# A change to a kernel

A Trainium2 kernel in raw Bass. Each change is traced through the code before it is run; then its result is given, and at the end why.

## The inputs

From the reference program:

~~~python
kernel_name = 'mk_flamingo_gated_d2_seqx_r4_29f782'
~~~

The reference program's inputs, by name, type and shape:

~~~text
x: float32 [8, 256, 256]
ctx_1024: float32 [8, 77, 256]
mask_1x1xSxS2_bk1: bool [1, 1, 256, 77]
g_xattn: float32 [2]
g_ffn: float32 [2]
L0_xattn_Wq: float32 [256, 256]
L0_xattn_bq: float32 [256]
L0_xattn_Wk: float32 [256, 256]
L0_xattn_bk: float32 [256]
L0_xattn_Wv: float32 [256, 256]
L0_xattn_bv: float32 [256]
L0_xattn_Wp: float32 [256, 256]
L0_xattn_bp: float32 [256]
L0_ffn_input_patterns: float32 [2048, 256]
L0_ffn_process_input_weights: float32 [1024, 2048]
L0_ffn_process_values: float32 [1024, 128]
L0_ffn_output_input_weights: float32 [2048, 128]
L0_ffn_output_patterns: float32 [2048, 256]
L1_xattn_Wq: float32 [256, 256]
L1_xattn_bq: float32 [256]
L1_xattn_Wk: float32 [256, 256]
L1_xattn_bk: float32 [256]
L1_xattn_Wv: float32 [256, 256]
L1_xattn_bv: float32 [256]
L1_xattn_Wo: float32 [256, 256]
L1_xattn_bo: float32 [256]
L1_ffn_gate_w: float32 [16, 256]
L1_ffn_Wg: float32 [16, 512, 256]
L1_ffn_Wu: float32 [16, 512, 256]
L1_ffn_Wd: float32 [16, 256, 512]
L1_ffn_Ws_g: float32 [512, 256]
L1_ffn_Ws_u: float32 [512, 256]
L1_ffn_Ws_d: float32 [256, 512]
~~~

## The kernel

This version passes the check below. Parts that the changes do not touch are left out, as marked.

~~~python
from contextlib import ExitStack
import concourse.bass as bass
from concourse import mybir
from concourse.alu_op_type import AluOpType as ALU
ACT = mybir.ActivationFunctionType
AX = mybir.AxisListType.X
F32 = mybir.dt.float32
BF16 = mybir.dt.bfloat16
F32R = mybir.dt.float32r
U16 = mybir.dt.uint16
U8 = mybir.dt.uint8
U32 = mybir.dt.uint32
I32 = mybir.dt.int32
P = 128
B, S, D = 8, 256, 256
T = B * S
DC = D // P
# ... lines 18 to 23 left out
E, F, CAP = 16, 512, 32
FC = F // P
# ... lines 26 to 30 left out
def flamingo_kernel(nc, x_d, ctx_d, gates_d, mask_d, maskT_d, const_d, kone_d,
                    ropeA_d, ropeB_d, attn_d, pat_d, piw_d,
                    pv_d, oiw_d, op_d, gate_d, wg_d, wu_d, wd_d, sg_d, su_d, sd_d, out_d):
    with ExitStack() as ctx:
        def sem(name):
            return ctx.enter_context(nc.semaphore(name))
        starts = {}
        def rounded(name, where, at, cols):
            t = nc.alloc_sbuf_tensor_at(name, [P, cols], F32R, offset=starts[where] + 4 * at)
            return t[:, :]
        def region(name, cols):
            whole = ctx.enter_context(nc.sbuf_tensor(name, [P, cols], F32))
            starts[name] = nc.sbuf_base - 4 * cols
            at = [0]
            def take(n, start=None):
                lo = at[0] if start is None else start
# ... lines 47 to 54 stand in the diff
        qT = xnT_s[:, 0:2 * NG * S].rearrange("p (s g q) -> p s g q", s=2, g=NG)
        qraw = xnT_s[:, 1536:2304].rearrange("p (g q) -> p g q", g=NG)
        qrot = xnT_s[:, 2304:3072].rearrange("p (g q) -> p g q", g=NG)
        pcp = xnT_s[:, 3072:3072 + NP_]
# ... lines 59 to 65 stand in the diff
        pw, digit = cst[:, C_PW:C_DIG], cst[:, C_DIG:C_SEL]
        sel8, iota = cst[:, C_SEL:C_IOTA], cst[:, C_IOTA:C_HM]
        hmask, perm, gates = cst[:, C_HM:C_PERM], cst[:, C_PERM:C_GATE], cst[:, C_GATE:C_END]
        tg = keep(4)
        bn = keep(2 * 6).rearrange("p (t k) -> p t k", k=6)
        mv = keep(2 * 2).rearrange("p (t k) -> p t k", k=2)
        scrap, veps, rstd, mhalf, eps = keep(1), keep(2), keep(2), keep(2), keep(2)
        fbn = keep(2 * 6).rearrange("p (t k) -> p t k", k=6)
        fag = keep(2 * 2).rearrange("p (t k) -> p t k", k=2)
        fmv = keep(T // P * 2).rearrange("p (t k) -> p t k", k=2)
        fveps, frstd = keep(2), keep(T // P)
        ones_b = keep(64).bitcast(BF16)
        tri_b = keep(64).bitcast(BF16)
# ... lines 79 to 84 stand in the diff
        rden, ytmp = tk[:, 0:512], tk[:, 512:1024]
        tied, above, above_lo, eqb = (keep(64).bitcast(BF16) for _ in range(4))
        reached = xnT_s[:, 0:1024].bitcast(BF16).rearrange("p (c n) -> p c n", c=16)
        cntb = keep(4).bitcast(BF16)
        thr, pmax, mx8, mxd, rs8, dsum = (keep(8) for _ in range(6))
        wpad_s = keep(512)
        wpad = wpad_s.rearrange("p (c m) -> p c m", m=32)
        outp = keep(D)
        aggT = keep(8)
        mask_w, maskT_w = keep(2 * 20).bitcast(U32), keep(64).bitcast(U32)
        mask_u, maskT_u = mask_w.bitcast(U8).rearrange("p (t k) -> p t k", t=2), maskT_w.bitcast(U8)
        maskb = keep(80).bitcast(BF16).rearrange("p (t k) -> p t k", t=2)
        maskTb = keep(128).bitcast(BF16)
# ... lines 98 to 104 stand in the diff
        opt = big(16 * D, 0).rearrange("p (c n) -> p c n", c=16)
        kraw = big(NG * KB, 0).rearrange("p (g n) -> p g n", g=NG)
# ... lines 107 to 115 stand in the diff
        PT = vp(H * S, PT_AT).rearrange("p (h q) -> p h q", h=H)
        mpad_s = vp(2 * NG * P)
# ... lines 118 to 124 stand in the diff
        wv = awt[:, 1152:1664].rearrange("p (c m) -> p c m", c=DC)
        wp = awt[:, 1664:2176].rearrange("p (c m) -> p c m", c=DC)
        bv, bp, bq, bk = awt[:, 2176:2432], awt[:, 2432:2688], awt[:, 2688:2691], awt[:, 2691:2694]
        ctxT = att(DC * KB).rearrange("p (c n) -> p c n", c=DC)
        kT = att(NG * KB).rearrange("p (g n) -> p g n", g=NG)
        kbd = att(2 * NG * GH * SK).rearrange("p (s h k) -> p s h k", s=2, k=SK)
        rope = att(2 * S)
        ropeA, ropeB = rope[:, 0:S], rope[:, S:2 * S]
        attnT = att(DC * S).rearrange("p (c q) -> p c q", c=DC)
        kbr = rounded("kbr", "att", PAT_AT, NG * GH * SK).rearrange("p (h k) -> p h k", k=SK)
        pat_s = att(1024 + 368, PAT_AT)
        pat = pat_s[:, 0:1024].rearrange("p (s n) -> p s n", s=2)
        xhi = rounded("xhi", "keep", T // P * D, DC * T).rearrange("p (c t) -> p c t", c=DC)
# ... lines 138 to 149 stand in the diff
        posT = wpad_s[:, 0:256].rearrange("p (t m) -> p t m", t=2)
# ... lines 151 to 167 stand in the diff
        fstat_done, faggr_done, fmv_done, fveps_done, frstd_done = (sem("fstat_done"), sem("faggr_done"), sem("fmv_done"), sem("fveps_done"),
                                                                    sem("frstd_done"))
        stat_done, mv_done, veps_done, rstd_done = sem("stat_done"), sem("mv_done"), sem("veps_done"), sem("rstd_done")
        xn_done, xt_ps, xt_done = sem("xn_done"), sem("xt_ps"), sem("xt_done")
        k_ps, k_raw, k_perm, k_mulA, k_mulB, kT_done = (sem("k_ps"), sem("k_raw"), sem("k_perm"), sem("k_mulA"),
                                                        sem("k_mulB"), sem("kT_done"))
        v_ps, v_done = sem("v_ps"), sem("v_done")
        q_ps, q_raw, q_perm, q_mulA, q_mulB, q_done = (sem("q_ps"), sem("q_raw"), sem("q_perm"), sem("q_mulA"),
                                                       sem("q_mulB"), sem("q_done"))
        qr_done = sem("qr_done")
        kbd_done, rowmax_ps, rowmax_done = sem("kbd_done"), sem("rowmax_ps"), sem("rowmax_done")
        mT_ps, mT_done, score_ps, exp_done, pv_ps = (sem("mT_ps"), sem("mT_done"), sem("score_ps"), sem("exp_done"),
                                                     sem("pv_ps"))
        rden_done, attn_done, proj_ps, bias_done, x_done = (sem("rden_done"), sem("attn_done"), sem("proj_ps"),
                                                            sem("bias_done"), sem("x_done"))
        any_ps, any_done = sem("any_ps"), sem("any_done")
        xlo_done, pat_split = sem("xlo_done"), sem("pat_split")
        phi_done = sem("phi_done")
        ia_ps, ia_done = sem("ia_ps"), [sem(f"ia_done{j}") for j in range(4)]
        tk_step, tk_cnt, tk_tot = sem("tk_step"), sem("tk_cnt"), sem("tk_tot")
        pr_ps, pr_copied, pr_cols, pa_done = sem("pr_ps"), sem("pr_copied"), sem("pr_cols"), sem("pa_done")
        sm_dve, sm_pe, sm_act = sem("sm_dve"), sem("sm_pe"), sem("sm_act")
        agg_ps, agg_done, oa_ps, oa_done = sem("agg_ps"), sem("agg_done"), sem("oa_ps"), sem("oa_done")
        op_ps, op_copied, op_rows, x2_done = sem("op_ps"), sem("op_copied"), sem("op_rows"), sem("x2_done")
        logT_ps, logT_done = sem("logT_ps"), sem("logT_done")
        rt_dve, rt_pe, rt_act = sem("rt_dve"), sem("rt_pe"), sem("rt_act")
        g_done, gw_done, disp_ps, disp_done = sem("g_done"), sem("gw_done"), sem("disp_ps"), sem("disp_done")
        gwt_ps, gwt_done = sem("gwt_ps"), sem("gwt_done")
        gu_ps, gelu_done, h_done, down_ps, down_done = (sem("gu_ps"), sem("gelu_done"), sem("h_done"),
                                                        sem("down_ps"), sem("down_done"))
        comb_ps, y_done = sem("comb_ps"), sem("y_done")
        block = ctx.enter_context(nc.Block())
        def bslice(b):
            return bass.ds(b * S, S)
# ... lines 202 to 217 left out
        def _(sp):
            x_t = x_d.rearrange("(t p) d -> p t d", p=P)
            sp.dma_start(cst[:, 0:C_GATE], const_d).then_inc(const_in, 16)
            sp.dma_start(gates, gates_d).then_inc(const_in, 16)
            sp.dma_start(awt, attn_d[0, :, 0:2694]).then_inc(attn_in, 16)
            sp.dma_start(ctxT, ctx_d).then_inc(attn_in, 16)
            sp.dma_start(x_sb[:, 0:4, :], x_t[:, 0:4, :]).then_inc(x_in, 16)
            for s in range(2):
                sp.dma_start(kbd[GR:P, s, :, :], kone_d).then_inc(kone_in, 16)
            sp.dma_start(x_sb[:, 4:16, :], x_t[:, 4:16, :]).then_inc(x_rest_in, 16)
            sp.dma_start(mask_w, mask_d.rearrange("p t k -> p (t k)")).then_inc(mask_in, 16)
            sp.dma_start(maskT_w, maskT_d).then_inc(mask_in, 16)
            sp.dma_start(ropeA[0:GR, :], ropeA_d).then_inc(mask_in, 16)
            sp.dma_start(ropeB[0:GR, :], ropeB_d).then_inc(mask_in, 16)
            sp.dma_start(piw, piw_d).then_inc(piw_in, 16)
            sp.dma_start(pvt, pv_d).then_inc(piw_in, 16)
            sp.dma_start(oiw, oiw_d).then_inc(piw_in, 16)
            sp.wait_ge(proj_ps, B)
            sp.wait_ge(x_done, B)
            for s in range(2):
                sp.dma_start(pat[:, s], pat_d[s]).then_inc(pat_in[s], 16)
            sp.dma_start(awt, attn_d[1, :, 0:2694]).then_inc(attn_in, 16)
            sp.dma_start(gate, gate_d).then_inc(gate_in, 16)
            with sp.Fori(1, 4) as t:
                for s in range(2):
                    sp.wait_ge(pat_split, t * 2 + (s - 1))
                    sp.dma_start(pat[:, s], pat_d[t * 2 + s]).then_inc(pat_in[s], 16)
# ... lines 245 to 273 stand in the diff
                             x_sb[:, 2 * b:2 * b + 2, :]).then_inc(out_done, 16)
            sp.wait_ge(out_done, 16 * B)
        @block.gpsimd
        def _(pool):
# ... lines 278 to 283 left out
            pool.memset(wpad_s, 0.0).then_inc(cleared, 1)
# ... lines 285 to 309 left out
            def rotary_a(b):
                pool.wait_ge(q_raw, b + 1)
                pool.tensor_tensor(qrot[0:GR], qraw[0:GR], ropeA[0:GR].unsqueeze(1).to_broadcast([GR, NG, S]),
                                   ALU.mult).then_inc(q_mulA, 1)
            pool.wait_ge(cleared, 7)
            for layer in range(2):
# ... lines 316 to 319 left out
                if layer == 1:
                    for j in range(6):
                        g, nh = divmod(j, 2)
                        pool.wait_ge(k_raw, j + 1)
                        pool.tensor_tensor(
                            kT[0:GR, g, 308 * nh:308 * nh + 308].rearrange("p (b k) -> p b k", k=SK),
                            kraw[0:GR, g, 308 * nh:308 * nh + 308].rearrange("p (b k) -> p b k", k=SK),
                            ropeA[0:GR, 0:SK].unsqueeze(1).to_broadcast([GR, 4, SK]), ALU.mult).then_inc(k_mulA, 1)
# ... lines 328 to 344 left out
                    inv_std_second(8 * layer + b, b)
                if layer == 0:
# ... lines 347 to 352 stand in the diff
            act.activation(tg, gates, ACT.Tanh).then_inc(tanh_done, 1)
            def copy_xt(n, out, bank=2):
                act.wait_ge(xt_ps, n + 1)
                act.activation(out, ps[:, bank, :].rearrange("p (c t) -> p c t", c=DC), ACT.Copy
                               ).then_inc(xt_done, 1)
# ... lines 358 to 369 left out
            def round_q(i, s):
                act.wait_ge(q_done, i + 1)
                act.activation(qr[0:GR], qT[0:GR, s], ACT.Copy).then_inc(qr_done, 1)
            for layer in range(2):
# ... lines 374 to 383 left out
                def step(i, b, s, first, last, ahead, layer=layer):
# ... lines 385 to 393 left out
                    for k in range(4):
                        act.wait_ge(score_ps, i * 4 + (k + 1))
                        a = 3 + 2 * (k % 2)
                        act.activation(PT[0:SK, 4 * k:4 * k + 4, :],
                                       ps[0:SK, a:a + 2, :].rearrange("p a (h q) -> p (a h) q", h=2), ACT.Exp
# ... lines 399 to 404 stand in the diff
                with act.Fori(0, B // 2) as t:
                    for j in range(2):
                        b = t * 2 + j
                        copy_xt(b + 8, xhi[:, :, bslice(b)], bank=1 + j)
                with act.Fori(0, 4) as t:
# ... lines 410 to 419 left out
                act.activation(pcp, ps[:, 2:4, :].rearrange("p a n -> p (a n)"), ACT.Copy).then_inc(pr_copied, 1)
# ... lines 421 to 427 left out
                act.activation(outp, ps[:, 5, 0:D], ACT.Copy).then_inc(op_copied, 1)
            def gelu_half(u, f):
# ... lines 430 to 436 stand in the diff
                act.activation(logT, ps[0:E, 7, 0:S], ACT.Copy).then_inc(logT_done, 1)
# ... lines 438 to 445 stand in the diff
                    act.wait_ge(disp_ps, DC * b + c + 1)
                    act.activation(XT[:, :, c, 32 * b:32 * b + 32],
                                   ps[:, lo + c, :].rearrange("p (e s) -> p e s", e=E), ACT.Copy).then_inc(disp_done, 1)
                act.wait_ge(gwt_ps, b + 1)
# ... lines 450 to 471 stand in the diff
            def mm(out, lhsT, rhs, start=True, stop=True):
                return pe.matmul(out, lhsT, rhs, start=start, stop=stop, skip_group_check=True)
            def transpose_xn(n, src, bank=2):
                pe.wait_ge(xn_done, n * 2 + 2)
                for c in range(DC):
                    for t in range(2):
                        at = (c * 2 + t) * P
# ... lines 479 to 498 left out
            for layer in range(2):
# ... lines 500 to 508 left out
                def project_values():
                    for b in range(B):
                        bank = 7 if b % 2 == 0 else 0
# ... lines 512 to 519 left out
                if layer == 1:
# ... lines 521 to 528 left out
                    mm(ps[:, 7, 0:S], ones_b[0:SK, :], seen[0:SK, :]).then_inc(any_ps, 1)
# ... lines 530 to 532 left out
                pe.wait_ge(xt_done, 16 * layer + 1)
# ... lines 534 to 543 left out
                def step(i, b, s, first, last, ahead, layer=layer):
                    n = i + 8 * layer
                    def row_scores(t):
                        for g in range(NG):
                            bank = (3, 4, 5)[g] if t == 0 else (6, 7, 0)[g]
# ... lines 549 to 567 left out
                    for t in range(2):
# ... lines 569 to 572 left out
                        if not last:
                            if t == 0:
                                pe.wait_ge(xt_done, n + 2)
# ... lines 576 to 587 left out
                    def weigh_values(c):
                        bank = 7 if c == 0 else 0
# ... lines 590 to 619 left out
                for b in range(B):
                    pe.wait_ge(xt_done, b + 7)
                    if b >= 2:
                        pe.wait_ge(xlo_done, b - 1)
                    transpose_xn(b + 8, xn[:, b % 2], bank=1 + b % 2)
                pe.wait_ge(xt_done, 2 * B)
                pe.wait_ge(xlo_done, B)
                def four_chunks(t, first):
                    for u in range(4):
                        if u % 2 == 0:
                            pe.wait_ge(pat_split, t * 2 + (u // 2 + 1))
                        at = 256 * (u % 2)
# ... lines 632 to 643 left out
                def top_k(j, chunks):
                    n, base = 8 * chunks, (0, 20, 39)[j]
                    def count(first, more):
                        for half in range(2):
                            pe.wait_ge(tk_cnt, first + half)
# ... lines 649 to 657 left out
                    pe.wait_ge(tk_cnt, base + 18)
                    mm(ps[:, 7, 0:n], ones_b, cntb.unsqueeze(1).to_broadcast([P, chunks, 8]), True, False)
                    pe.wait_ge(tk_cnt, base + 19)
# ... lines 661 to 681 left out
                mm(ps[:, 6, 128:136], onesf[0:8, :], mxd[0:8, :]).then_inc(sm_pe, 1)
                pe.wait_ge(sm_dve, 7)
                mm(ps[:, 6, 136:144], onesf, dsum).then_inc(sm_pe, 1)
# ... lines 685 to 695 left out
                for c in range(16):
                    g = c % 4
                    ins = mm(ps[32 * g:32 * g + 32, 5, 0:D], wpad[:, c, :], opt[:, c, :], c < 4, c >= 12)
                ins.then_inc(op_ps, 1)
                pe.wait_ge(op_copied, 1)
                for b in range(B):
# ... lines 702 to 748 stand in the diff
            shared_half(8)
            shared_half(9)
# ... lines 751 to 757 left out
            for t in range(2):
                ins = pe.transpose(ps[:, 7, P * t:P * t + P], posm[:, P * t:P * t + P], ident)
# ... lines 760 to 766 stand in the diff
                if b == 0:
                    pe.wait_ge(h_done, 2 * B)
                elif b == 1:
                    pe.wait_ge(down_done, B)
                else:
                    pe.wait_ge(disp_done, DC * (b - 1))
# ... lines 773 to 780 left out
                for g in range(4):
                    for t in range(2):
                        at = S * (g % 2) + P * t
                        ins = pe.transpose(ps[:, lo + 2 + g // 2, at:at + P], GW[b % 2][:, t, P * g:P * g + P], ident)
                ins.then_inc(gwt_ps, 1)
            pe.wait_ge(disp_done, DC * B)
            pe.wait_ge(gwt_done, B)
            def four_experts(t, first):
# ... lines 789 to 807 stand in the diff
            for b in range(B):
                if b >= 2:
# ... lines 810 to 816 left out
        def _(dve):
# ... lines 818 to 828 left out
            def normalise(i, b, out):
                dve.wait_ge(rstd_done, i + 1)
                for t in range(2):
                    dve.tensor_scalar(out[:, t, :], x_sb[:, b * 2 + t, :], mv[:, t, 0:1], rstd[:, t:t + 1],
                                      ALU.subtract, ALU.mult).then_inc(xn_done, 1)
# ... lines 834 to 844 left out
            def normalise_second(i, b, out):
                dve.wait_ge(frstd_done, i + 1)
# ... lines 847 to 852 stand in the diff
                                  ps[:, 1, :].rearrange("p (t d) -> p t d", t=2),
                                  bp.unsqueeze(1).to_broadcast([P, 2, D]), ALU.add).then_inc(bias_done, 1)
# ... lines 855 to 859 left out
            def rotary_b(i, b, s):
                dve.wait_ge(q_perm, b + 1)
                dve.tensor_tensor(qT[0:GR, s], ps_all[0:GR, 1:3, :].rearrange("p a n -> p (a n)")[:, 0:NG * S]
                                  .rearrange("p (g q) -> p g q", g=NG),
                                  ropeB[0:GR].unsqueeze(1).to_broadcast([GR, NG, S]), ALU.mult).then_inc(q_mulB, 1)
# ... lines 865 to 867 left out
            for layer in range(2):
# ... lines 869 to 871 left out
                if layer == 0:
                    dve.tensor_scalar(bqs[0:GR], bq[0:GR], -0.25, None, ALU.mult).then_inc(bqs_done, 1)
# ... lines 874 to 885 left out
                if layer == 0:
                    dve.wait_ge(x_rest_in, 16)
                    dve.wait_ge(mask_in, 64)
                    dve.tensor_scalar(maskb[:, :, 0:SK], mask_u[:, :, 0:SK], MASKED, None, ALU.mult).then_inc(prepared, 1)
                    dve.tensor_scalar(maskTb, maskT_u, MASKED, None, ALU.mult).then_inc(prepared, 1)
                    dve.tensor_scalar(seen, maskT_u, -1.0, 1.0, ALU.mult, ALU.add).then_inc(prepared, 1)
# ... lines 892 to 907 left out
                def step(i, b, s, first, last, ahead, layer=layer):
# ... lines 909 to 924 left out
                        normalise(i + 2, b + 2, xn[:, s])
                    if not first:
# ... lines 927 to 932 stand in the diff
                        dve.wait_ge(pv_ps, i * 2 + (c + 1))
                        dve.reciprocal(rd, ps[:, bank, S:2 * S]).then_inc(rden_done, 1)
                        if layer == 0:
                            dve.wait_ge(rden_done, i * 2 + (c + 1))
                        else:
                            dve.wait_ge(rden_done, b * 4 + (2 * B + 2 * c + 1))
                            dve.tensor_tensor(rd, rd, anyv, ALU.mult).then_inc(rden_done, 1)
                            dve.wait_ge(rden_done, b * 4 + (2 * B + 2 * c + 2))
                        dve.tensor_tensor(attnT[:, c, :], ps[:, bank, 0:S], rd, ALU.mult).then_inc(attn_done, 1)
                    if last:
                        add_projection(i, b, layer)
                steps(dve, layer, step)
                dve.wait_ge(x_done, B * (layer + 1))
# ... lines 946 to 961 stand in the diff
                        dve.wait_ge(ia_ps, t * 16 + (8 * s - 8))
                    dve.tensor_copy(phi[:, s], pat[:, s]).then_inc(phi_done, 1)
                    dve.wait_ge(phi_done, t * 2 + (s + 1))
                    dve.tensor_tensor(plo[:, s], pat[:, s], phi[:, s], ALU.subtract).then_inc(pat_split, 1)
# ... lines 966 to 975 left out
                def top_k(j, data, chunks, k, out):
# ... lines 977 to 994 left out
                    def search(keys, tot0):
# ... lines 996 to 998 left out
                        for it in range(DIGITS):
                            dve.scalar_tensor_tensor(out=chunked(level), in0=digit.unsqueeze(2).to_broadcast([P, RADIX, 8]),
                                                     scalar=float(RADIX ** (DIGITS - 1 - it)),
                                                     in1=thr.unsqueeze(1).to_broadcast([P, RADIX, 8]),
                                                     op0=ALU.mult, op1=ALU.add).then_inc(tk_step, 1)
# ... lines 1004 to 1011 left out
                            dve.scalar_tensor_tensor(out=met, in0=ps[:, 7, 0:P], scalar=float(k), in1=level,
                                                     op0=ALU.is_ge, op1=ALU.mult).then_inc(tk_step, 1)
# ... lines 1014 to 1028 left out
                    dve.tensor_tensor(eq_, eq_, tied_, ALU.mult).then_inc(tk_cnt, 1)
# ... lines 1030 to 1038 left out
                dve.tensor_tensor(wpad[:, :, 0:8], acts.rearrange(chunk8, b=8), selm.rearrange(chunk8, b=8),
                                  ALU.mult).then_inc(tk_cnt, 1)
# ... lines 1041 to 1047 left out
                dve.tensor_scalar(mxd[0:8, :], ident[0:8, 0:8], mx8[0:8, 0:1], None, ALU.mult).then_inc(sm_dve, 1)
# ... lines 1049 to 1052 left out
                dve.tensor_tensor(g64, acts[:, 0:64].rearrange(chunk8, b=8), rs8.unsqueeze(1).to_broadcast([P, 8, 8]),
                                  ALU.subtract).then_inc(sm_dve, 1)
                dve.wait_ge(sm_act, 1)
                dve.tensor_tensor(s64, g64, s64, ALU.mult).then_inc(sm_dve, 1)
# ... lines 1057 to 1062 left out
                dve.tensor_tensor(s64, s64, rs8.unsqueeze(1).to_broadcast([P, 8, 8]), ALU.mult).then_inc(sm_dve, 1)
# ... lines 1064 to 1067 left out
                dve.tensor_tensor(wpad[:, :, 0:8], acts.rearrange(chunk8, b=8), selm.rearrange(chunk8, b=8),
                                  ALU.mult).then_inc(tk_cnt, 1)
                for b in range(B):
                    dve.wait_ge(op_rows, b + 1)
                    xt = x_sb[:, 2 * b:2 * b + 2, :]
                    dve.scalar_tensor_tensor(out=xt, in0=ps[:, 1 + b % 2, 0:D].unsqueeze(1).to_broadcast([P, 2, D]),
                                             scalar=tg[:, 2:3], in1=xt, op0=ALU.mult, op1=ALU.add
# ... lines 1075 to 1084 stand in the diff
                dve.scalar_tensor_tensor(out=xt, in0=ps[:, 4 + u % 2, :].rearrange("p (t d) -> p t d", t=2),
# ... lines 1086 to 1095 stand in the diff
                count[0] += 1
                ins.then_inc(rt_dve, 1)
                dve.wait_ge(rt_dve, count[0])
            logits = ps[:, 7, 256:512].rearrange("p (t e) -> p t e", e=E)
            pr3 = probs.rearrange("p (t e) -> p t e", e=E)
# ... lines 1101 to 1123 left out
            route(dve.tensor_tensor_scan(cum, probs, work, 0.0, ALU.mult, ALU.add))
            route(dve.tensor_tensor(posm, cum, work, ALU.mult))
            shared_half(12)
            dve.wait_ge(rt_pe, 3)
# ... lines 1128 to 1134 stand in the diff
                    if b >= 2:
                        dve.wait_ge(disp_ps, DC * (b - 1))
                        dve.wait_ge(gw_done, 2 * (b - 1))
                    dve.tensor_tensor(G[s][:, t].rearrange("p (e s) -> p e s", e=E),
                                      iota.unsqueeze(1).to_broadcast([P, E, 32]),
                                      posT[:, t, E * b:E * b + E].unsqueeze(2).to_broadcast([P, E, 32]), ALU.is_equal
                                      ).then_inc(g_done, 1)
                for t in range(2):
                    dve.wait_ge(g_done, 2 * b + t + 1)
                    if b >= 2:
                        dve.wait_ge(gwt_ps, b - 1)
                    dve.tensor_tensor(GW[s][:, t].rearrange("p (e s) -> p e s", e=E),
# ... lines 1147 to 1156 stand in the diff
                dve.scalar_tensor_tensor(out=xt, in0=ps[:, 6 + b % 2, :].rearrange("p (t d) -> p t d", t=2),
                                         scalar=tg[:, 3:4], in1=xt, op0=ALU.mult, op1=ALU.add).then_inc(y_done, 1)
# ... lines 1159 to 1237 left out
~~~

## The check

Each version is built for the chip and then run in the instruction-level simulator with its race detector on. The run must end, and the outputs must be finite and agree with the reference within bounds. A version can fail by a data race, a semaphore race, a deadlock, NaN or inf, wrong values, a read of memory that it has not written, or a refusal by the build. The simulator fills memory that was never written with NaN and refuses most reads of bytes that still belong to an earlier tile. The race detector takes semaphore waits and drains, with what follows from them, as order. Queue order serves between TensorE's matmuls and transposes, except in the row-tile case below; on another engine it does not order a compute instruction's write after an earlier compute instruction's read, whatever the distance. It also counts as data races, when nothing orders them, two engines on one PSUM bank and 32-partition quadrant, reads included; two matmuls from different row tiles of one tiling mode into one bank and quadrant; and two Pool instructions in which different Q7 cores both read or both write the same 16 partitions, the cores being counted from each operand's start partition. A wait on an engine's compute instruction covers its earlier compute instructions. Most reads of SBUF or PSUM bytes last written under another tensor's name are refused, padding included.

## Change 1, to the kernel above

~~~diff
--- before.py
+++ after.py
@@ -47,8 +47,11 @@
                 at[0] = lo + n
                 assert at[0] <= cols, (name, at[0], cols)
                 return whole[:, lo:lo + n]
-            return take
-        keep = region("keep", 13900)
+            def used(multiple):
+                at[0] = -(-at[0] // multiple) * multiple
+                return at[0]
+            return take, used
+        keep, keep_used = region("keep", 13904)
         x_sb = keep(T // P * D).rearrange("p (t d) -> p t d", d=D)
         xnT_s = keep(DC * T)
         xnT = xnT_s.rearrange("p (c t) -> p c t", c=DC)
@@ -59,7 +62,8 @@
         qr = rounded("qr", "keep", T // P * D + 3072, NG * S).rearrange("p (g q) -> p g q", g=NG)
         xn_s = keep(2 * 2 * D)
         xn = xn_s.rearrange("p (s t d) -> p s t d", s=2, d=D)
-        xnT_b = keep(DC * S).rearrange("p (c t) -> p c t", c=DC)
+        xnT_b_s = keep(DC * S)
+        xnT_b = xnT_b_s.rearrange("p (c t) -> p c t", c=DC)
         cst = keep(C_END)
         ident, onesf = cst[:, C_ID:C_ONE], cst[:, C_ONE:C_TRI]
         par = cst[:, C_PAR:C_PW].rearrange("p (a m) -> p a m", a=2)
@@ -79,6 +83,7 @@
         ident_b = keep(64).bitcast(BF16)
         bqs = keep(NG)
         acts = keep(128)
+        TK_AT = keep_used(8)
         tk = keep(8 * 128)
         key, flip, met, gtm, selm = (tk[:, 128 * j:128 * j + 128] for j in range(5))
         khi, klo, level = (tk[:, 640 + 64 * j:704 + 64 * j].bitcast(U16) for j in range(3))
@@ -98,7 +103,7 @@
         seen = keep(128).bitcast(BF16)
         anyv = keep(S)
         gate = keep(DC * E).rearrange("p (c e) -> p c e", c=DC)
-        big = region("big", 19456)
+        big, _ = region("big", 19456)
         piw = big(16 * NP_).rearrange("p (c n) -> p c n", c=16)
         pvt = big(8 * DV).rearrange("p (c n) -> p c n", c=8)
         oiw = big(NO)
@@ -107,9 +112,7 @@
         XT = big(E * DC * S, 2048).rearrange("p (e c t) -> p e c t", e=E, c=DC)
         EO = big(4 * B * D, 0).rearrange("p (g b d) -> p g b d", g=4, b=B)
         xn_all = big(T // P * D, 10240).rearrange("p (t d) -> p t d", d=D)
-        sw = big(3072)
-        hT = big(2 * FC * S).rearrange("p (s f n) -> p s f n", s=2, f=FC)
-        vp = region("vp", 8192)
+        vp, _ = region("vp", 8192)
         V = vp(B * D).rearrange("p (b d) -> p b d", b=B)
         Vpad = vp(2 * H * 32).rearrange("p (s h m) -> p s h m", s=2, h=H)
         PT_AT = B * D + 2 * H * 32
@@ -118,7 +121,7 @@
         mpad = mpad_s.rearrange("p (t g m) -> p t g m", t=2, g=NG)
         GWT = vp(B * 4 * S, 0).rearrange("p (b g t) -> p b g t", b=B, g=4)
         PAT_AT = 9576
-        att = region("att", PAT_AT + 1392)
+        att, _ = region("att", PAT_AT + 1392)
         awt = att(2176 + 518)
         wq = awt[:, 0:576].rearrange("p (c g m) -> p c g m", c=DC, g=NG)
         wk = awt[:, 576:1152].rearrange("p (c g m) -> p c g m", c=DC, g=NG)
@@ -138,12 +141,25 @@
         xlo = rounded("xlo", "vp", PT_AT, DC * T).rearrange("p (c t) -> p c t", c=DC)
         phi = rounded("phi", "att", 3928, 1024).rearrange("p (s n) -> p s n", s=2)
         plo = rounded("plo", "keep", T // P * D + DC * T, 1024).rearrange("p (s n) -> p s n", s=2)
-        ew = att(2 * 3072, 0)
-        hgl = att(2 * 512).rearrange("p (f n) -> p f n", f=2)
-        eo_s = att(2 * 2 * D)
-        eo = eo_s.rearrange("p (s t d) -> p s t d", s=2, d=D)
-        GW = [att(1024).rearrange("p (t n) -> p t n", t=2) for _ in range(2)]
-        G = [a.rearrange("p (t n) -> p t n", t=2) for a in (xn_s, eo_s)]
+        WCOLS = 2 * DC * F + FC * D
+        raw = [att(WCOLS, 2 * WCOLS), big(WCOLS, 16384)]
+        hgl = att(1024).rearrange("p (f n) -> p f n", f=2)
+        hval = att(512)
+        whi = [rounded("whi0", "att", 0, WCOLS), rounded("whi1", "big", 10240, WCOLS),
+               rounded("swhi", "big", 0, WCOLS)]
+        wlo = [rounded("wlo0", "att", WCOLS, WCOLS), rounded("wlo1", "big", 10240 + WCOLS, WCOLS),
+               rounded("swlo", "big", WCOLS, WCOLS)]
+        SHARED = 2
+        KEEP_X, KEEP_XN = T // P * D, T // P * D + DC * T
+        hhi_s, hlo_s = rounded("hhi_s", "big", 6144, 2048), rounded("hlo_s", "big", 8192, 2048)
+        hhi_e, hlo_e = rounded("hhi_e", "keep", KEEP_X, 2048), rounded("hlo_e", "keep", KEEP_X + 2048, 2048)
+        thi = [rounded("thi0", "keep", KEEP_XN, 512), rounded("thi1", "keep", TK_AT, 512)]
+        tlo = [rounded("tlo0", "keep", KEEP_XN + 512, 512), rounded("tlo1", "keep", TK_AT + 512, 512)]
+        ghi = ctx.enter_context(nc.sbuf_tensor("ghi", [P, DC * E], F32R))[:, :]
+        glo = ctx.enter_context(nc.sbuf_tensor("glo", [P, DC * E], F32R))[:, :]
+        eo = [a.rearrange("p (t d) -> p t d", t=2) for a in (xnT_b_s, wpad_s)]
+        G = [a.rearrange("p (t n) -> p t n", t=2) for a in (xn_s, xnT_s[:, 0:1024])]
+        GW = [xnT_s[:, 1024 * j:1024 * j + 1024].rearrange("p (t n) -> p t n", t=2) for j in (1, 2)]
         logT = anyv[0:E, :]
         probs, sc2_s, work, posm = (tk[:, 256 * j:256 * j + 256] for j in range(4))
         sc2 = sc2_s.rearrange("p (t m) -> p t m", t=2)
@@ -151,17 +167,16 @@
         cum = wpad_s[:, 256:512]
         ps = ctx.enter_context(nc.psum_tensor("ps", [P, 8, 512], F32))
         ps_all = ps[:, :, :]
-        def weights(base):
-            return (base[:, 0:1024].rearrange("p (c f) -> p c f", c=DC),
-                    base[:, 1024:2048].rearrange("p (c f) -> p c f", c=DC),
-                    base[:, 2048:3072].rearrange("p (f d) -> p f d", f=FC))
-        expert_w = [weights(ew[:, 3072 * s:3072 * s + 3072]) for s in range(2)]
-        shared_w = weights(sw)
+        PIECES = [bass.ds(1024 * j, 1024) for j in range(3)]
         x_rest_in = sem("x_rest_in")
         x_in, const_in, attn_in, mask_in = sem("x_in"), sem("const_in"), sem("attn_in"), sem("mask_in")
         kone_in, pat_in = sem("kone_in"), [sem("pat_in0"), sem("pat_in1")]
         piw_in, op_in, gate_in, sw_in = sem("piw_in"), sem("op_in"), sem("gate_in"), sem("sw_in")
-        egu_in, ed_in = [sem("egu_in0"), sem("egu_in1")], [sem("ed_in0"), sem("ed_in1")]
+        ew_in = [sem("ew_in0"), sem("ew_in1")]
+        gu_hi, d_hi, t_hi = sem("gu_hi"), sem("d_hi"), sem("t_hi")
+        gu_split, d_split, t_split = sem("gu_split"), sem("d_split"), sem("t_split")
+        sw_hi, sw_split, gate_hi, gate_split = sem("sw_hi"), sem("sw_split"), sem("gate_hi"), sem("gate_split")
+        hval_done, hhi_done = sem("hval_done"), sem("hhi_done")
         eo_moved = [sem("eo_moved0"), sem("eo_moved1")]
         out_done = sem("out_done")
         cleared, prepared, tanh_done, bqs_done = sem("cleared"), sem("prepared"), sem("tanh_done"), sem("bqs_done")
@@ -245,29 +260,32 @@
             sp.wait_ge(pr_ps, 1)
             sp.dma_start(opt, op_d).then_inc(op_in, 16)
             sp.wait_ge(oa_ps, 1)
-            for w, d in zip(shared_w, (sg_d, su_d, sd_d)):
-                sp.dma_start(w, d).then_inc(sw_in, 16)
+            for piece, d in zip(PIECES, (sg_d, su_d, sd_d)):
+                sp.dma_start(raw[1][:, piece], d).then_inc(sw_in, 16)
+            def load_expert(x, slot):
+                for piece, d in zip(PIECES, (wg_d, wu_d, wd_d)):
+                    sp.dma_start(raw[slot][:, piece], d[x]).then_inc(ew_in[slot], 16)
             sp.wait_ge(x_done, 2 * B)
-            for e in range(2):
-                for w, d, arrived in zip(expert_w[e], (wg_d, wu_d, wd_d), (egu_in, egu_in, ed_in)):
-                    sp.dma_start(w, d[e]).then_inc(arrived[e], 16)
+            load_expert(0, 0)
+            sp.wait_ge(sw_split, 3)
+            load_expert(1, 1)
+            sp.wait_ge(gu_split, 2)
+            sp.wait_ge(d_split, 1)
+            load_expert(2, 0)
             def expert_traffic(t, q, load):
-                s = q % 2
                 if load:
-                    sp.wait_ge(gu_ps, t * 8 + 2 * (B + q + 1))
-                    for w, d in zip(expert_w[s][0:2], (wg_d, wu_d)):
-                        sp.dma_start(w, d[t * 4 + (q + 2)]).then_inc(egu_in[s], 16)
-                    sp.wait_ge(down_ps, t * 4 + (B + q + 1))
-                    sp.dma_start(expert_w[s][2], wd_d[t * 4 + (q + 2)]).then_inc(ed_in[s], 16)
+                    sp.wait_ge(gu_split, t * 8 + (2 * q + 4))
+                    sp.wait_ge(d_split, t * 4 + (q + 2))
+                    load_expert(t * 4 + (q + 3), (q + 1) % 2)
                 sp.wait_ge(down_done, t * 4 + (B + q + 1))
                 for g in range(4):
-                    sp.dma_start(EO[32 * q:32 * q + 32, t, g::4, :], eo[32 * g:32 * g + 32, s, :, :]
-                                 ).then_inc(eo_moved[s], 16)
+                    sp.dma_start(EO[32 * q:32 * q + 32, t, g::4, :], eo[q % 2][32 * g:32 * g + 32]
+                                 ).then_inc(eo_moved[q % 2], 16)
             with sp.Fori(0, 3) as t:
                 for q in range(4):
                     expert_traffic(t, q, True)
             for q in range(4):
-                expert_traffic(3, q, q < 2)
+                expert_traffic(3, q, q == 0)
             for b in range(B):
                 sp.wait_ge(y_done, b + 1)
                 sp.dma_start(out_d.rearrange("(t p) d -> p t d", p=P)[:, 2 * b:2 * b + 2, :],
@@ -347,6 +365,18 @@
                     pool.wait_ge(ia_ps, 64)
                     pool.memset(PT[64:P].rearrange("p h q -> p (h q)"), 0.0).then_inc(cleared, 1)
                     pool.wait_ge(cleared, 8)
+            def low_parts(t, q):
+                x, slot = t * 4 + q, q % 2
+                pool.wait_ge(d_hi, x + 1)
+                pool.tensor_tensor(wlo[slot][:, PIECES[2]], raw[slot][:, PIECES[2]], whi[slot][:, PIECES[2]],
+                                   ALU.subtract).then_inc(d_split, 1)
+                pool.wait_ge(t_hi, x + 1)
+                pool.tensor_tensor(tlo[slot], XT[:, x:x + 1, :, :].rearrange("p o c t -> p (o c t)")
+                                   if isinstance(x, int) else XT[:, bass.ds(x, 1), :, :].rearrange("p o c t -> p (o c t)"),
+                                   thi[slot], ALU.subtract).then_inc(t_split, 1)
+            with pool.Fori(0, E // 4) as t:
+                for q in range(4):
+                    low_parts(t, q)
         @block.scalar
         def _(act):
             act.wait_ge(const_in, 32)
@@ -399,6 +429,12 @@
                                        ).then_inc(exp_done, 1)
                     if not last:
                         round_q(i + 1, 1 - s)
+                    elif layer == 1:
+                        act.wait_ge(gate_in, 16)
+                        act.activation(ghi, gate.rearrange("p c e -> p (c e)"), ACT.Copy).then_inc(gate_hi, 1)
+                        act.wait_ge(sw_in, 48)
+                        for piece in PIECES:
+                            act.activation(whi[SHARED][:, piece], raw[1][:, piece], ACT.Copy).then_inc(sw_hi, 1)
                 steps(act, layer, step)
                 if layer == 1:
                     break
@@ -430,7 +466,7 @@
                 act.wait_ge(gu_ps, u * 2 + (f + 1))
                 act.activation(hgl[:, f, :], ps[:, 2 * f, :], ACT.Gelu).then_inc(gelu_done, 1)
             for b in range(B):
-                copy_xt(24 + b, xnT[:, :, bslice(b)], bank=6)
+                copy_xt(24 + b, xhi[:, :, bslice(b)], bank=6)
                 if b > 0:
                     gelu_half((b - 1) // 2, (b - 1) % 2)
                 act.wait_ge(logT_ps, b + 1)
@@ -438,8 +474,18 @@
             gelu_half(3, 1)
             act.wait_ge(rt_dve, 2)
             act.activation(probs, probs, ACT.Exp).then_inc(rt_act, 1)
+            def round_weights(slot, piece):
+                act.activation(whi[slot][:, PIECES[piece]], raw[slot][:, PIECES[piece]], ACT.Copy
+                               ).then_inc(d_hi if piece == 2 else gu_hi, 1)
+            def round_tokens(x, slot):
+                act.activation(thi[slot], XT[:, bass.ds(x, 1), :, :].rearrange("p o c t -> p (o c t)"), ACT.Copy
+                               ).then_inc(t_hi, 1)
             for h in range(8, 16):
                 gelu_half(h // 2, h % 2)
+                if h == 10:
+                    act.wait_ge(ew_in[0], 48)
+                if h in (10, 12, 14):
+                    round_weights(0, (h - 10) // 2)
             for b in range(B):
                 lo = 4 * (b % 2)
                 for c in range(DC):
@@ -450,22 +496,35 @@
                 act.activation(GWT[:, b].rearrange("p g t -> p (g t)"),
                                ps[:, lo + 2:lo + 4, :].rearrange("p a n -> p (a n)"), ACT.Copy
                                ).then_inc(gwt_done, 1)
+            act.wait_ge(disp_done, DC * B)
+            round_tokens(0, 0)
             def expert_out(u, s, reused):
                 act.wait_ge(down_ps, u + 1)
                 if reused is not None:
                     act.wait_ge(eo_moved[s], reused)
-                act.activation(eo[:, s], ps[:, 4 + s, :].rearrange("p (t d) -> p t d", t=2), ACT.Copy
+                act.activation(eo[s], ps[:, 4 + s, :].rearrange("p (t d) -> p t d", t=2), ACT.Copy
                                ).then_inc(down_done, 1)
-            def four_experts(t, first):
+            def four_experts(t, first, last):
                 for q in range(4):
                     u = t * 4 + (B + q)
+                    slot = (q + 1) % 2
+                    more = not (last and q == 3)
+                    if more:
+                        act.wait_ge(ew_in[slot], t * 96 + 48 * ((q + 1) // 2 + 1))
+                        round_weights(slot, 0)
                     gelu_half(u, 0)
-                    gelu_half(u, 1)
+                    if more:
+                        round_weights(slot, 1)
                     if not (first and q == 0):
                         expert_out(u - 1, (q - 1) % 2, None if first and q < 3 else t * 128 + 64 * ((q - 1) // 2))
-            four_experts(0, True)
-            with act.Fori(1, E // 4) as t:
-                four_experts(t, False)
+                    if more:
+                        round_weights(slot, 2)
+                        round_tokens(t * 4 + (q + 1), slot)
+                    gelu_half(u, 1)
+            four_experts(0, True, False)
+            with act.Fori(1, E // 4 - 1) as t:
+                four_experts(t, False, False)
+            four_experts(E // 4 - 1, False, True)
             expert_out(B + E - 1, 1, 64 * (E // 2 - 1))
         @block.tensor
         def _(pe):
@@ -702,47 +761,60 @@
                     if b >= 2:
                         pe.wait_ge(x2_done, b - 1)
                     mm(ps[:, 1 + b % 2, 0:D], sel8[:, b:b + 1].to_broadcast([P, P]), outp).then_inc(op_rows, 1)
-            def gate_up(u, f, w, rhs, first=False):
+            def split_products(out, w, x, first, last):
+                for j, (lhsT, rhs) in enumerate(((w[0], x[0]), (w[0], x[1]), (w[1], x[0]))):
+                    ins = mm(out, lhsT, rhs, first and j == 0, last and j == 2)
+                return ins
+            def gate_up(u, f, slot, tokens, first=False):
                 if not first:
                     pe.wait_ge(h_done, u * 2 + (f - 1))
-                for bank, m in ((2 * f, w[0]), (2 * f + 1, w[1])):
+                for m in range(2):
                     for a in range(2):
-                        at = P * (2 * f + a)
                         for c in range(DC):
-                            ins = mm(ps[:, bank, S * a:S * a + S], m[:, c, at:at + P], rhs(c), c == 0, c == DC - 1)
+                            at = 1024 * m + F * c + P * (2 * f + a)
+                            ins = split_products(ps[:, 2 * f + m, S * a:S * a + S],
+                                                 (whi[slot][:, at:at + P], wlo[slot][:, at:at + P]), tokens(c),
+                                                 c == 0, c == DC - 1)
                 ins.then_inc(gu_ps, 1)
-            def down(u, s, w, first=False):
+            def down(u, s, slot, h, first=False):
                 pe.wait_ge(h_done, u * 2 + 2)
                 if not first:
                     pe.wait_ge(down_done, u)
                 for t in range(2):
                     for f in range(FC):
-                        ins = mm(ps[:, 4 + s, D * t:D * t + D], hT[:, s, f, P * t:P * t + P], w[2][:, f, :],
-                                 f == 0, f == FC - 1)
+                        at, row = 2048 + D * f, 1024 * s + S * f + P * t
+                        ins = split_products(ps[:, 4 + s, D * t:D * t + D],
+                                             (h[0][:, row:row + P], h[1][:, row:row + P]),
+                                             (whi[slot][:, at:at + D], wlo[slot][:, at:at + D]), f == 0, f == FC - 1)
                 ins.then_inc(down_ps, 1)
             def shared_half(h):
                 u, f = h // 2, h % 2
-                gate_up(u, f, shared_w, lambda c: xnT[:, c, S * u:S * u + S], u == 0)
+                gate_up(u, f, SHARED, lambda c: (xhi[:, c, S * u:S * u + S], xlo[:, c, S * u:S * u + S]), u == 0)
                 if f == 0 and u > 0:
-                    down(u - 1, (u - 1) % 2, shared_w, u == 1)
+                    down(u - 1, (u - 1) % 2, SHARED, (hhi_s, hlo_s), u == 1)
             def logits_to_rows(b):
                 pe.wait_ge(logT_done, b + 1)
                 for t in range(2):
                     at = 256 + E * (2 * b + t)
                     ins = pe.transpose(ps[:, 7, at:at + E], logT[:, P * t:P * t + P], ident[0:E, 0:E])
                 return ins
-            pe.wait_ge(gate_in, 16)
+            pe.wait_ge(gate_split, 1)
             pe.wait_ge(x_done, 2 * B)
             for b in range(B):
+                if b > 0:
+                    pe.wait_ge(xlo_done, B + b)
                 transpose_xn(24 + b, xn_all[:, 2 * b:2 * b + 2, :], bank=6)
                 if b == 1:
-                    pe.wait_ge(sw_in, 48)
+                    pe.wait_ge(sw_split, 3)
                 if b > 0:
                     shared_half(b - 1)
                     logits_to_rows(b - 1)
                 pe.wait_ge(xt_done, 24 + b + 1)
+                pe.wait_ge(xlo_done, B + b + 1)
                 for c in range(DC):
-                    ins = mm(ps[0:E, 7, 0:S], gate[:, c, :], xnT[:, c, S * b:S * b + S], c == 0, c == DC - 1)
+                    ins = split_products(ps[0:E, 7, 0:S], (ghi[:, E * c:E * c + E], glo[:, E * c:E * c + E]),
+                                         (xhi[:, c, S * b:S * b + S], xlo[:, c, S * b:S * b + S]),
+                                         c == 0, c == DC - 1)
                 ins.then_inc(logT_ps, 1)
             shared_half(7)
             logits_to_rows(B - 1).then_inc(rt_pe, 1)
@@ -760,7 +832,7 @@
             ins.then_inc(rt_pe, 1)
             for h in range(13, 16):
                 shared_half(h)
-            down(B - 1, 1, shared_w)
+            down(B - 1, 1, SHARED, (hhi_s, hlo_s))
             for b in range(B):
                 lo = 4 * (b % 2)
                 pe.wait_ge(g_done, 2 * b + 2)
@@ -789,19 +861,20 @@
                 for q in range(4):
                     s = q % 2
                     u = t * 4 + (B + q)
-                    pe.wait_ge(egu_in[s], t * 64 + 32 * (q // 2 + 1))
-                    def rhs(c, q=q):
-                        return XT[:, t * 4 + q, c, :]
-                    gate_up(u, 0, expert_w[s], rhs)
+                    pe.wait_ge(gu_split, t * 8 + (2 * q + 2))
+                    pe.wait_ge(t_split, t * 4 + (q + 1))
+                    def tokens(c, s=s):
+                        return thi[s][:, S * c:S * c + S], tlo[s][:, S * c:S * c + S]
+                    gate_up(u, 0, s, tokens)
                     if not (first and q == 0):
-                        pe.wait_ge(ed_in[1 - s], t * 32 + 16 * ((q - 1) // 2 + 1))
-                        down(u - 1, 1 - s, expert_w[1 - s])
-                    gate_up(u, 1, expert_w[s], rhs)
+                        pe.wait_ge(d_split, t * 4 + q)
+                        down(u - 1, 1 - s, 1 - s, (hhi_e, hlo_e))
+                    gate_up(u, 1, s, tokens)
             four_experts(0, True)
             with pe.Fori(1, E // 4) as t:
                 four_experts(t, False)
-            pe.wait_ge(ed_in[1], 16 * E // 2)
-            down(B + E - 1, 1, expert_w[1])
+            pe.wait_ge(d_split, E)
+            down(B + E - 1, 1, 1, (hhi_e, hlo_e))
             for s in range(2):
                 pe.wait_ge(eo_moved[s], 64 * E // 2)
             pe.wait_ge(down_done, B + E)
@@ -847,6 +920,10 @@
                 for t in range(2):
                     dve.tensor_scalar(out[:, t, :], x_sb[:, 2 * b + t, :], fmv[:, 2 * b + t, 0:1],
                                       frstd[:, 2 * b + t:2 * b + t + 1], ALU.subtract, ALU.mult).then_inc(xn_done, 1)
+            def low_part(n, b, bank):
+                dve.wait_ge(xt_done, n + 1)
+                dve.tensor_tensor(xlo[:, :, S * b:S * b + S], ps[:, bank, :].rearrange("p (c t) -> p c t", c=DC),
+                                  xhi[:, :, S * b:S * b + S], ALU.subtract).then_inc(xlo_done, 1)
             def add_projection(i, b, layer):
                 dve.wait_ge(proj_ps, i + 1)
                 dve.tensor_tensor(ytmp.rearrange("p (t d) -> p t d", t=2),
@@ -927,6 +1004,10 @@
                         stats_second(i - 1, b - 1)
                     if layer == 1 and not last:
                         rotary_b(i + 1, b + 1, 1 - s)
+                    if last and layer == 1:
+                        dve.wait_ge(gate_hi, 1)
+                        dve.tensor_tensor(glo, gate.rearrange("p c e -> p (c e)"), ghi, ALU.subtract
+                                          ).then_inc(gate_split, 1)
                     for c in range(DC):
                         bank = 7 if c == 0 else 0
                         rd = rden[:, S * c:S * c + S]
@@ -946,16 +1027,12 @@
                 stats_second(8 * layer + B - 1, B - 1)
                 if layer == 1:
                     break
-                def low_part(b):
-                    dve.wait_ge(xt_done, b + 9)
-                    dve.tensor_tensor(xlo[:, :, S * b:S * b + S], ps[:, 1 + b % 2, :].rearrange("p (c t) -> p c t", c=DC),
-                                      xhi[:, :, S * b:S * b + S], ALU.subtract).then_inc(xlo_done, 1)
                 for b in range(B):
                     dve.wait_ge(xt_ps, b + 7)
                     normalise_second(b, b, xn[:, b % 2])
                     if b > 0:
-                        low_part(b - 1)
-                low_part(B - 1)
+                        low_part(8 + b - 1, b - 1, 1 + (b - 1) % 2)
+                low_part(8 + B - 1, B - 1, 1 + (B - 1) % 2)
                 def split_patterns(t, s, free):
                     dve.wait_ge(pat_in[s], t * 16 + 16)
                     if not free:
@@ -1075,10 +1152,22 @@
                                              ).then_inc(x2_done, 1)
             for b in range(B):
                 normalise_second(8 + b, b, xn_all[:, 2 * b:2 * b + 2, :])
-            def gated(u, s, f):
+                if b < 3:
+                    dve.wait_ge(sw_hi, b + 1)
+                    dve.tensor_tensor(wlo[SHARED][:, PIECES[b]], raw[1][:, PIECES[b]], whi[SHARED][:, PIECES[b]],
+                                      ALU.subtract).then_inc(sw_split, 1)
+                if b in (1, 2):
+                    low_part(24 + b - 1, b - 1, 6)
+            def gated(u, s, f, h, after):
+                at = 1024 * s + 512 * f
                 dve.wait_ge(gelu_done, u * 2 + (f + 1))
-                dve.tensor_tensor(hT[:, s, 2 * f:2 * f + 2, :].rearrange("p f n -> p (f n)"), hgl[:, f, :],
-                                  ps[:, 2 * f + 1, :], ALU.mult).then_inc(h_done, 1)
+                if after:
+                    dve.wait_ge(h_done, u * 2 + f)
+                dve.tensor_tensor(hval, hgl[:, f, :], ps[:, 2 * f + 1, :], ALU.mult).then_inc(hval_done, 1)
+                dve.wait_ge(hval_done, u * 2 + (f + 1))
+                dve.tensor_copy(h[0][:, at:at + 512], hval).then_inc(hhi_done, 1)
+                dve.wait_ge(hhi_done, u * 2 + (f + 1))
+                dve.tensor_tensor(h[1][:, at:at + 512], hval, h[0][:, at:at + 512], ALU.subtract).then_inc(h_done, 1)
             def add_shared(u):
                 dve.wait_ge(down_ps, u + 1)
                 xt = x_sb[:, 2 * u:2 * u + 2, :]
@@ -1086,10 +1175,16 @@
                                          scalar=tg[:, 3:4], in1=xt, op0=ALU.mult, op1=ALU.add
                                          ).then_inc(down_done, 1)
             def shared_half(h):
-                gated(h // 2, h // 2 % 2, h % 2)
+                gated(h // 2, h // 2 % 2, h % 2, (hhi_s, hlo_s), h > 0)
                 if h % 2 == 0 and h > 0:
                     add_shared(h // 2 - 1)
+            def low_weights(x, slot, piece):
+                dve.wait_ge(gu_hi, x * 2 + (piece + 1))
+                dve.tensor_tensor(wlo[slot][:, PIECES[piece]], raw[slot][:, PIECES[piece]],
+                                  whi[slot][:, PIECES[piece]], ALU.subtract).then_inc(gu_split, 1)
             for h in range(8):
+                if h > 0 and h + 1 < B:
+                    low_part(24 + h + 1, h + 1, 6)
                 shared_half(h)
             count = [0]
             def route(ins):
@@ -1128,7 +1223,10 @@
             route(dve.tensor_copy(posT, ps[:, 7, 0:S].rearrange("p (t m) -> p t m", t=2)))
             for h in range(13, 16):
                 shared_half(h)
+                if h < 15:
+                    low_weights(0, 0, h - 13)
             add_shared(B - 1)
+            dve.wait_ge(gu_ps, 2 * B)
             for b in range(B):
                 s = b % 2
                 for t in range(2):
@@ -1147,10 +1245,15 @@
                                       G[s][:, t].rearrange("p (e s) -> p e s", e=E),
                                       sc2[:, t, E * b:E * b + E].unsqueeze(2).to_broadcast([P, E, 32]), ALU.mult
                                       ).then_inc(gw_done, 1)
-            with dve.Fori(0, E // 2) as t:
+            def two_experts(t, last):
                 for s in range(2):
                     for f in range(2):
-                        gated(t * 2 + (B + s), s, f)
+                        if not (last and s == 1):
+                            low_weights(t * 2 + (s + 1), 1 - s, f)
+                        gated(t * 2 + (B + s), s, f, (hhi_e, hlo_e), True)
+            with dve.Fori(0, E // 2 - 1) as t:
+                two_experts(t, False)
+            two_experts(E // 2 - 1, True)
             for b in range(B):
                 dve.wait_ge(comb_ps, b + 1)
                 xt = x_sb[:, 2 * b:2 * b + 2, :]
~~~

### Trace

Step 1. Hunks in order.
- `region` returns `take, used`; keep grows from 13900 to 13904 columns. `xnT_b_s` is named, and `TK_AT = keep_used(8)` is placed before `tk`.
- big loses `sw` and `hT`; vp and att unpack the pair.
- New views: `raw`, `hgl`, `hval`, `whi/wlo` (three slots), `hhi/hlo`, `thi/tlo`, `ghi/glo`, `eo`, `G`, `GW`.
- Semaphores: egu_in and ed_in go; ew_in, the hi/split sets, hval_done and hhi_done come.
- SP loads fp32 weights into `raw` under split counts.
- Pool makes wlo piece 2 and tlo.
- ACT rounds gate, shared weights, expert weights and tokens; `copy_xt(24+b)` now writes xhi.
- PE uses three products per block, on banks 0–3 (gate/up), 4–5 (down), 7 (logits).
- DVE makes glo, swlo, xlo, the h split and wlo pieces 0 and 1.

Step 2. Space. Is the keep assert safe? Columns before `tk`: 4096+4096+1024+512+C_END+95+128+195 = 10146+C_END. From `tk` onward: 2836. The old region held 12982+C_END ≤ 13900, so C_END ≤ 918. Rounding 10146+C_END up to 8 gives at most 11064, and 11064+2836 = 13900 ≤ 13904. The assert cannot fire. Regions: 13904+19456+8192+10968 = 52520 columns = 210080 bytes; ghi and glo add 256, giving 210336 against about 208 KiB per the Trainium skill's SBUF page. Also 13904·4 is a multiple of 32, so `starts` stays aligned.

Step 3. Overlays in big. WCOLS = 3072. swhi 0–3072, swlo 3072–6144, hhi_s to 8192, hlo_s to 10240, whi1 10240–13312, wlo1 to 16384, raw[1] to 19456. XT lies at 2048–10240, over the shared weights and hidden. Does XT get written too soon? Its ACT copy waits `disp_ps`; PE issues that after `down(B - 1, 1, SHARED, ...)`, and DVE's reads of hhi_s precede h_done 16, which PE awaits. xn_all (10240–14336) lies under whi1; round_weights(1,0) runs after ACT waited `disp_done`, DC·B, so dispatch has finished. swhi over kraw: ACT writes after the last score_ps of layer 1, downstream of kT.

Step 4. raw[1] loads after `sp.wait_ge(oa_ps, 1)`. With pcp filling 3072:4096 and two banks, NP_ = 1024 and piw ends at 16384. So raw[1] lies over pvt and oiw. Their reads stand in left-out lines; by name they precede or are the oa matmul. Nothing printed contradicts that.

Step 5. Overlays in keep. hhi_e/hlo_e cover all of xnT_s, holding xhi, G[1] and GW. G[1] at b=1 overwrites xhi: `dve.wait_ge(gu_ps, 2 * B)` requires 16, so every shared gate/up has read it. hhi_e's first write follows gelu_done 17 ← gu_ps 17 ← PE's waits on disp_done 16 and gwt_done 8, and gwt needed gw_done. DVE's own reads of G[1] are thereby ordered. thi0/tlo0 sit on G[0]: ACT has waited gwt_ps 8, so G[0]'s DVE reads (b=6) and PE reads are done. thi1/tlo1 sit on probs/sc2/work/posm, written one expert later, after the same waits.

Step 6. Overlays in att. raw[0] 6144–9216, hgl 9216–10240, hval to 10752, size 10968. whi0 over awt: ACT waits ew_in[0] 48, whose DMA followed x_done 16, hence the layer's last bias add and projection.

Step 7. The xlo loop. PE b=0: transpose 24, waits xt_done 25 and xlo_done 9. DVE b=1 runs low_part(24,0,6) and meets it. PE b=1 needs sw_split 3: DVE gives it at b=2, before low_part(25). PE b=2 runs shared_half(1), then awaits xlo_done 11; DVE's h=1 turn runs low_part(26) before gated needs gelu_done 2. The last is h=6, low_part(31,7,6). Bank 6: DVE reads after ACT's xt_done, and PE's next transpose waits `xlo_done, B + b`. No collision.

Step 8. The h split. hval is one buffer; is it overwritten early? `dve.wait_ge(h_done, u * 2 + f)` closes that from the second half on. hgl slot f is refilled at half h after gu_ps h+1; PE required h_done h−1, covering half h−2. hhi slot reuse at u follows gate_up(u,0), issued after down(u−2).

Step 9. Expert counts. Expert 0: ACT rounds at h=10,12,14; DVE's low_weights at 13 and 14 wait gu_hi 1 and 2. Expert x rounds into slot x%2 while x−1 runs. Piece 0 at q follows gelu_half(u−1,1), so both gate halves of the previous occupant are read. Piece 2 follows expert_out(u−1), thus down of that occupant. Pool's wlo and tlo inherit this through d_hi and t_hi.

Step 10. SP. At x it loads x+3 after gu_split 2x+4 and d_split x+2: expert x+1, in the same slot, is split by DVE and Pool, whose waits cover ACT's reads. t=2,q=3 loads 14; `q == 0` loads 15. ACT waits: q=0 48, q=1 96, q=2 96, q=3 144, matching loads per slot. The middle loop runs t=1,2; t=3 drops the last rounding.

Step 11. Deadlock? ACT x=2 needs expert 3, issued at SP x=0 after d_split 2, fed by ACT x=0. ACT x=3 needs expert 4, issued at SP x=1 after down_done 9 and d_split 3, both from ACT x=1. PE x+1 needs t_split x+2, from ACT x before gelu_half(u,1). eo reuse: expert 2 waits eo_moved 64, expert 3 at t=1,q=0 waits 128−64 = 64. EO group t lies on XT experts 4(t−1)..4t−1, already rounded. No cycle.

Step 12. Arithmetic. gate_up's column 1024m+512c+128(2f+a) and down's 2048+256f match the pieces; h columns 1024s+256f match gated's 512-wide halves. Products hi·hi, hi·lo, lo·hi carry one start and one stop, and groups sharing a bank run one after another. Each operand starts at partition 0; Pool has no PSUM operand.

Step 13. DMA shapes. The old targets were 3-D views (`p c f`); now `raw[slot][:, piece]` is [128,1024] against `d[x]`. If `d[x]` is 3-D and the builder demands equal shapes, it would refuse. The declarations are left out, and the Trainium skill does not say, so the verdict does not rest on it.

Step 14. No fault stands on the printed lines. The riskiest new access is G[1] and hhi_e over xhi, closed by `dve.wait_ge(gu_ps, 2 * B)` and the gelu_done chain. The forecast is a pass, with residual doubt over the DMA shape and the left-out readers of oiw.

Verdict before the run: it passes the check (chance of passing: 77 in 100).

### Result

The version passed the check.

## Why change 1 passed

A near version deadlocked:

~~~text
DeadlockException: Deadlock detected!
simulate(): machine quiescent with 64 timeline(s) still parked — deadlock:
  core 0 I-133: parked on SemWait { wait: SyncWait { sync_type: semaphore, id: 117, ant_name: Some("gu_split"), wait_mode: sem_ge_imm, wait_value: Some(2), wait_reg: None }, receive_overhead_ns: 0 }
  core 0 I-1697: parked on SemWait { wait: SyncWait { sync_type: semaphore, id: 212, ant_name: Some("gu_ps"), wait_mode: sem_ge_imm, wait_value: Some(3), wait_reg: None }, receive_overhead_ns: 8 }
[cut]
~~~

From that version to this one:

~~~diff
--- before.py
+++ after.py
@@ -1157,5 +1157,5 @@
                     dve.tensor_tensor(wlo[SHARED][:, PIECES[b]], raw[1][:, PIECES[b]], whi[SHARED][:, PIECES[b]],
                                       ALU.subtract).then_inc(sw_split, 1)
-                if b > 0:
+                if b in (1, 2):
                     low_part(24 + b - 1, b - 1, 6)
             def gated(u, s, f, h, after):
@@ -1184,7 +1184,7 @@
                                   whi[slot][:, PIECES[piece]], ALU.subtract).then_inc(gu_split, 1)
             for h in range(8):
+                if h > 0 and h + 1 < B:
+                    low_part(24 + h + 1, h + 1, 6)
                 shared_half(h)
-                if h == 0:
-                    low_part(24 + B - 1, B - 1, 6)
             count = [0]
             def route(ins):
~~~

The likeliest place to break was the loop among DVE, ACT and PE around `low_part`. DVE is one in-order stream, so where `low_part` stands decides what it blocks.

PE's `shared_half(2)`, run at its b=3, begins with `pe.wait_ge(h_done, u * 2 + (f - 1))`, that is h_done 1. Only DVE's `gated` gives it, after the normalise loop. In the near version `if b > 0` put low_part(28) in that loop at b=5, waiting for xt_done 29. That needs transpose 28, which PE issues at b=4, after the blocked `shared_half(2)`. No gate/up 3 can run.

The message shows a wait for `gu_ps` 3, likely ACT's `gelu_half(1, 0)`, and one for `gu_split` 2, likely SP's, downstream. The parked DVE and PE waits are not in the printed part.

This version keeps only low_part(24) and low_part(25) there, and `if h > 0 and h + 1 < B:` runs 26 to 31 just before `shared_half` 1 to 6. low_part(28) then follows shared halves 0 to 2, so h_done 1 is already given. The rule comes from the code's semaphores and the message.

On a chip. No chip run of this version is shown, and a pass in the simulator leaves that open.

The trace in hindsight. Step 7 decides: it runs the same chain, with xlo_done 9, sw_split 3, low_part(26) at h=1 and low_part(31,7,6) at h=6, and the counts recompute. It stops short of naming PE's wait for h_done 1, the link that the near version broke. Steps 2, 8, 9, 10 and 11 also recompute: 210336 bytes against about 208 KiB, hgl's h_done h−1, ACT's 48, 96, 96, 144, and eo_moved 64.



Step 4, on pvt and oiw, rested on left-out lines, as did step 5's gwt and gw_done link and step 13's DMA shapes. The pass settles them for the simulator and the build.

To carry over. When a change adds a wait to a loop on an in-order engine, list what that engine gives only after the loop, and check that the awaited work on the other engine does not queue behind a wait for it.
